# A change to a kernel

A Trainium2 kernel in raw Bass. Each change is traced through the code before it is run; then its result is given, and at the end why.

## The inputs

The reference program's inputs, by name, type and shape:

~~~text
L0_attn_hidden_states: float32 [8, 256, 256]
L0_attn_wq: float32 [256, 2048]
L0_attn_wk: float32 [256, 512]
L0_attn_wv: float32 [256, 512]
L0_attn_wo: float32 [2048, 256]
L0_attn_query_scale: float32 [128]
L0_attn_key_scale: float32 [128]
L0_ffn_Wg: float32 [8, 256, 256]
L0_ffn_Wu: float32 [8, 256, 256]
L0_ffn_Wd: float32 [8, 256, 256]
L0_ffn_Ga: float32 [2, 256, 64]
L0_ffn_Gb: float32 [2, 64, 256]
L0_ffn_Ua: float32 [2, 256, 64]
L0_ffn_Ub: float32 [2, 64, 256]
L0_ffn_Da: float32 [2, 256, 64]
L0_ffn_Db: float32 [2, 64, 256]
L0_ffn_Wr: float32 [256, 8]
L0_ffn_temperature: float32 [1]
L0_c: float32 [8, 256]
L0_wmod: float32 [256, 1536]
~~~

## The kernel

This version passes the check below. Parts that the changes do not touch are left out, as marked.

~~~python
from contextlib import ExitStack
import numpy as np
import concourse.bass as bass
from concourse import mybir
F32 = mybir.dt.float32
F32R = mybir.dt.float32r
ALU = mybir.AluOpType
ACT = mybir.ActivationFunctionType
AX_X = mybir.AxisListType.X
P = 128
B, S, E = 8, 256, 256
H, KV, D = 16, 4, 128
# ... lines 13 to 16 left out
TT = S // P
KT = E // P
NT = B * TT
SLOTS = H // 2
QKV = (2 * KV + H) * D
CHUNK = 512
CHUNKS = QKV // CHUNK
CENTER = 1.0 / np.e
LOWER, UPPER = 0.5 - float(np.log(4.0 / 3.0)), 0.5
SCALE = 1.0 / float(np.sqrt(D)) / CAP
ORDER = (NL, NL + 1, *range(NL), *range(NL + 2, NE))
LOW = {e: n for e, n in enumerate(ORDER) if n < NL}
# ... lines 29 to 47 stand in the diff
FIRST_OF = {e: min(m for m, tile in enumerate(TILES) if tile[0] == e) for e in range(NE)}
LAST_OF = {e: max(m for m, tile in enumerate(TILES) if tile[0] == e) for e in range(NE)}
SLOT_UP = {59: [0], 60: [1], 61: [2], 62: [3], 63: [4], 64: [5, 6], 65: [7]}
# ... lines 51 to 58 stand in the diff
SLOT_ROUTE |= {ROUTE_FROM[LATE - 1] + at: [(LATE - 1, n) for n in pieces] for at, pieces in
               {0: (0,), 2: (1, 2), 4: (3, 4), 5: (5, 6), 6: (7, 8), 7: (9, 10), 8: (11, 12)}.items()}
LATE_ROUTE = {2 * NEXT + 3: [0], 2 * NEXT + 4: [1, 2], 2 * NEXT + 5: [3, 4], 2 * NEXT + 6: [5, 6, 7], 2 * NEXT + 7: [8, 9, 10, 11, 12]}
LATE_ROUTE_EXP = {NEXT + 2: 0, NEXT + 3: 1}
LOW_STEPS = {NEXT + 1: [0, 1], NEXT + 2: [2], NEXT + 4: [3], NEXT + 5: [4, 5]}
EXPERT_STEPS = {FIRST_OF[e] - 2: [(e, 0), (e, 1), (e, 2)] for e in range(3, NE)}
EXPERT_STEPS |= {FIRST_OF[2] - 2: [(2, 0), (2, 1)], FIRST_OF[2] - 1: [(2, 2)]}
# ... lines 66 to 73 stand in the diff
    b, i = divmod(s, SLOTS)
    first = [(0, p) for p in FIRST_PROJ.get(s, ())]
    return first + [(b + later, p) for later, p in SLOT_PROJ[i] if 0 < b + later < B]
def turns_of(s):
# ... lines 78 to 83 stand in the diff
def second(s, place):
    b, i = divmod(s, SLOTS)
    return b - 1 if i == place and 1 <= b < B else None
def turn_list():
    order = [(("h", 0), 0)]
    for s in range(FIRST, LAST + 1):
# ... lines 90 to 108 left out
def last_with(kind, n):
    return max((g for g in range(n) if kind(g) == kind(n)), default=None)
def down_before(d):
    m, half = divmod(d, 2)
    return max((2 * w + half for w in range(m) if TILES[w][1] == TILES[m][1]), default=None)
def build(nc, a, out):
# ... lines 115 to 118 left out
    def sb(name, shape, dt=F32):
        offset = at[0]
        at[0] += -(-4 * int(np.prod(shape[1:])) // 32) * 32
        return place(name, shape, dt, offset)
    def ps(name, shape):
        return ctx.enter_context(nc.psum_tensor(name, shape, F32))
    def sem(name):
        return ctx.enter_context(nc.semaphore(name))
    with ctx:
# ... lines 128 to 130 left out
        powers = sb("powers", [P, 18])
# ... lines 132 to 141 left out
        kcol = sb("kcol", [P, 1])
        stats2 = sb("stats2", [P, TT, 6])
        stats = sb("stats", [P, TT, 6])
        mv = sb("mv", [P, TT, 2])
# ... lines 146 to 155 stand in the diff
        cT = sb("cT", [P, KT, B])
        scT = sb("scT", [P, KT, B])
        wo_at = at[0]
        wo_hi = sb("wo_hi", [P, H, E], F32R)
# ... lines 160 to 162 left out
        for par in (1, 0):
# ... lines 164 to 166 left out
            vaug[par] = sb(f"vaug{par}", [P, TT, KV, D + 1])
# ... lines 168 to 173 left out
        probs = sb("probs", [P, 2, 2 * 2 * S])
        o_rows = sb("o_rows", [P, TT, 2, D])
# ... lines 176 to 183 left out
        prod = sb("prod", [P, 2, 2, 4, D])
        rows_at = at[0]
        rows = sb("rows", [P, RING, 4, D])
        sq_at = at[0]
        sq = sb("sq", [P, 2, 4, D])
        h_hi = sb("h_hi", [P, KT, S], F32R)
        h_lo = sb("h_lo", [P, KT, S], F32R)
        cs_at = at[0]
        cs = sb("cs", [P, TT, 2, D])
# ... lines 193 to 218 left out
        def raw_w(c):
            kind, n = LOADS[c]
            return raw_p[:, n] if kind == "w" else raw_o[:, n % RAW_RING]
        wmod_sb = x_all[:, TT:TT + 6 * KT, :].rearrange("p (k j) e -> p k (j e)", k=KT)
        grow, gabs, gsgn, gfin = (spare[0:B, n, :] for n in range(4))
        gates_dram = nc.dram_tensor("gate_rows_dram", (B, 2 * E), F32, kind="Internal").ap()
        ps_proj = ps("ps_proj", [P, 2, 512])
        ps_turn = ps("ps_turn", [P, 2, 512])
        ps_s = ps("ps_s", [P, 2, 512])
        ps_o = ps("ps_o", [P, 512])
        ps_y = ps("ps_y", [P, 512])
        ps_g = [ps_proj[:, 0, :], ps_s[:, 0, :]]
        ps_u = [ps_proj[:, 1, :], ps_s[:, 1, :]]
        ps_d = [ps_turn[:, 1, :], ps_o[:]]
        x_in = [sem("x_first"), sem("x_rest")]
        raw_in = [sem(f"raw_in{n}") for n in range(len(LOADS))]
        expert_in = [sem("expert_in0"), sem("expert_in1")]
# ... lines 236 to 241 stand in the diff
        low_in = sem("low_in")
        out_done = sem("out_done")
        silu_c = sem("silu_c")
        mod_cols = sem("mod_cols")
# ... lines 246 to 264 left out
        proj_ready = sem("proj_ready")
        square_ready = sem("square_ready")
        summed = sem("summed")
        rotated = sem("rotated")
# ... lines 269 to 274 stand in the diff
        v_ready = sem("v_ready")
        k_hi = sem("k_hi")
        k_split = sem("k_split")
        q_hi = sem("q_hi")
# ... lines 279 to 330 left out
        def _(sp):
# ... lines 332 to 352 left out
            def gate(b):
                sp.dma_start(gates_a[:, b % 2, :], gates_dram[b, 0:E].unsqueeze(0).broadcast_to([P, E])).then_inc(gates_in[b % 2], 16)
# ... lines 355 to 363 left out
            sp.wait_ge(h2_split, 1 + max(BATCH_OF_H2.index(b) for b in (4, 5)))
# ... lines 365 to 372 left out
            sp.dma_start(gates_b[:], gates_dram[:, E:2 * E].unsqueeze(0).broadcast_to([P, B, E])).then_inc(gates_b_in, 16)
# ... lines 374 to 384 left out
        def _(pe):
            def three(dst, hi, lo, w_h, w_l, first, last):
                pe.matmul(dst, hi, w_h, start=first, stop=False, skip_group_check=True)
                pe.matmul(dst, hi, w_l, start=False, stop=False, skip_group_check=True)
                return pe.matmul(dst, lo, w_h, start=False, stop=last, skip_group_check=True)
            def modulation_columns(dst, blocks):
                for j, block_of in enumerate(blocks):
                    for et in range(KT):
                        for k in range(KT):
                            at = block_of * E + et * P
                            mm = pe.matmul(dst[:, (2 * j + et) * B:(2 * j + et + 1) * B], wmod_sb[:, k, at:at + P],
                                           scT[:, k, :], start=(j == 0 and et == 0 and k == 0), stop=(k == KT - 1),
                                           skip_group_check=True)
                mm.then_inc(mod_cols, 1)
            def bank_free(n, bank):
# ... lines 400 to 402 left out
                kind, *of = key
                if kind == "h":
                    pe.wait_ge(h_split, of[0] + 1)
                elif kind == "h2":
                    pe.wait_ge(h2_mod, 2 * of[0] + 2)
                elif kind == "l":
                    pe.wait_ge(logits_read, of[0] + 1)
                elif kind == "o":
# ... lines 411 to 413 left out
                else:
                    pe.wait_ge(q_split, NQ * of[0] + of[1] - TT + 1)
# ... lines 416 to 425 left out
            def turn_rows(b, r):
                bank = bank_of(("r", b, r))
                bank_free(TURN[("r", b, r)], bank)
                pe.wait_ge(rows_ready, NR * b + r + 1)
                for i in range(4):
                    mm = pe.transpose(ps_turn[:, bank, i * P:(i + 1) * P], rows[:, (NR * b + r) % RING, i, :], ident[:])
                mm.then_inc(rope_turned, 1)
            def turn_o(s):
                bank = bank_of(("o", s))
                bank_free(TURN[("o", s)], bank)
                pe.wait_ge(o_rows_ready, TT * s + TT)
                for t in range(TT):
                    for h in range(2):
# ... lines 439 to 452 stand in the diff
                    pe.wait_ge(w_lo_done, LOADS.index(("w", c)) + 1)
                for k in range(KT):
                    mm = three(ps_proj[:, u % 2, :], h_hi[:, k, t * P:(t + 1) * P], h_lo[:, k, t * P:(t + 1) * P],
                               w_hi[:, c, k, :], w_lo[:, c, k, :], k == 0, k == KT - 1)
                mm.then_inc(proj_ready, 1)
            def scores(s):
                b, i = divmod(s, SLOTS)
                g, pair = divmod(i, 2)
                pe.wait_ge(q_split, NQ * b + 2 + 2 * g)
# ... lines 462 to 464 left out
                for t in range(TT):
                    q = slice(2 * pair, 2 * pair + 2)
                    mm = three(ps_s[:, t, :], kT_hi[b % 2][:, t, g, :], kT_lo[b % 2][:, t, g, :],
# ... lines 468 to 470 left out
            def weighted(s, t):
                b, i = divmod(s, SLOTS)
# ... lines 473 to 475 left out
                if i == 0:
                    pe.wait_ge(v_ready, TT * b + TT)
                if s == 0 and t == 0:
                    pe.wait_ge(mod_ready, 4)
                for h in range(2):
                    for k in range(TT):
                        at = (2 * k + h) * S + t * P
                        mm = pe.matmul(ps_o[:, h * (D + 1):(h + 1) * (D + 1)], probs[:, s % 2, at:at + P],
                                       vaug[b % 2][:, k, i // 2, :], start=(h == 0 and k == 0), stop=(k == TT - 1),
                                       skip_group_check=True)
                mm.then_inc(pv_ready, 1)
            def out_proj(s):
                b, pair = divmod(s, SLOTS)
# ... lines 489 to 491 left out
                if b == 0:
                    pe.wait_ge(w_lo_done, LOADS.index(("o", pair // 2)) + 1)
# ... lines 494 to 508 left out
            def router_logits(b):
# ... lines 510 to 513 left out
                for t in range(TT):
                    for k in range(KT):
                        mm = pe.matmul(ps_turn[:, bank, t * NE:(t + 1) * NE], h2f[b][:, k, t * P:(t + 1) * P], wr[:, k, :],
                                       start=(t == 0 and k == 0), stop=(k == KT - 1), skip_group_check=True)
                mm.then_inc(logits_ready, 1)
            def up(g):
                m, f = divmod(g, 2)
# ... lines 521 to 523 left out
                if e == 0:
                    pe.wait_ge(h2_split, 1 + max(BATCH_OF_H2.index(b) for b in (2 * n, 2 * n + 1)))
                pair = up_pair(g)
                if (was := last_with(up_pair, g)) is not None:
                    pe.wait_ge(mid_done, was + 1)
                elif pair == 0:
                    pe.wait_ge(rotated, NR * B)
# ... lines 531 to 537 left out
            def down(d):
                m, half = divmod(d, 2)
# ... lines 540 to 543 left out
                if (was := last_with(down_bank, d)) is not None:
                    pe.wait_ge(acc_done, 2 * was + 2)
# ... lines 546 to 561 left out
            def low_rank(i):
                e, m3 = divmod(i, 3)
# ... lines 564 to 570 left out
                for k in range(KT):
                    mm = pe.matmul((ps_y[:], ps_turn[:, 0, :])[i % 2][:, k * F:(k + 1) * F], lowA[:, e, m3, k * P:(k + 1) * P],
                                   lowB[:, e, m3, :], start=(k == 0), stop=True, skip_group_check=True)
                mm.then_inc(low_ready, 1)
            def slot(s):
                units, turns = units_of(s), turns_of(s)
# ... lines 577 to 580 left out
                if live(s - 1):
                    weighted(s - 1, 0)
                for bb, p in units[:1]:
                    project(bb, p)
                for g in SLOT_UP.get(s, ())[:1]:
# ... lines 586 to 596 stand in the diff
                if (b2 := second(s, 6)) is not None:
                    turn_h2(b2)
                if (b2 := second(s, 7)) is not None:
                    router_logits(b2)
# ... lines 601 to 603 left out
                    out_proj(s - 2)
                for g in SLOT_UP.get(s, ())[1:]:
                    up(g)
            def keep_busy(count):
# ... lines 608 to 614 stand in the diff
            turn_h(0)
            keep_busy(6)
            slot(FIRST)
            keep_busy(4)
            slot(FIRST + 1)
            pe.wait_ge(wmod_in[1], 16)
            modulation_columns(ps_o[:], (3, 4))
            for j, block_of in enumerate((2, 5)):
                for k in range(KT):
                    mm = pe.matmul(ps_y[0:B, j * E:(j + 1) * E], scT[:, k, :],
                                   wmod_sb[:, k, block_of * E:(block_of + 1) * E],
                                   start=(j == 0 and k == 0), stop=(k == KT - 1), skip_group_check=True)
            mm.then_inc(mod_rows, 1)
            for s in range(FIRST + 2, LAST + 1):
                if s <= 0:
                    keep_busy(4)
# ... lines 631 to 643 left out
            down(2 * len(TILES) - 1)
        @block.scalar
        def _(act):
            act.dma_start(cT[:], a["cT"]).then_inc(c_in, 16)
# ... lines 648 to 653 stand in the diff
                kind, n = LOADS[c]
                dst = w_hi[:, n] if kind == "w" else wo_hi[:, 4 * n:4 * n + 4, :].rearrange("p (k h) e -> p k (h e)", k=KT)
                act.wait_ge(raw_in[c], 16)
                if c >= CHUNKS:
                    act.wait_ge(w_lo_done, CHUNKS)
                act.activation(dst, raw_w(c), ACT.Copy).then_inc(w_hi_done, 1)
# ... lines 660 to 681 left out
            def h_head(b):
                act.wait_ge(h_mod, 2 * b + 2)
                if b:
                    act.wait_ge(proj_ready, NP * b)
                act.activation(h_hi[:].rearrange("p k s -> p (k s)"), ps_turn[:, bank_of(("h", b)), :], ACT.Copy).then_inc(h_hi_done, 1)
# ... lines 687 to 694 stand in the diff
                        act.wait_ge(prologue_done, 3)
# ... lines 696 to 704 stand in the diff
                act.wait_ge(rope_turned, NR * b + r + 1)
                if b == 0:
                    act.wait_ge(prologue_done, 1)
                if b >= 2:
                    act.wait_ge(scores_ready, SLOTS * (b - 1))
                act.activation(kT_hi[b % 2][:, r], ps_turn[:, bank, :].rearrange("p (h q) -> p h q", h=KV), ACT.Copy,
                               scale=kcol[:, 0:1]).then_inc(k_hi, 1)
            def q_head(b, r):
                kind, g, t = ROT[r]
                bank = bank_of(("r", b, r))
                act.wait_ge(rope_turned, NR * b + r + 1)
                if (group := 4 * b + g) >= 2:
                    act.wait_ge(scores_ready, 2 * group - 2)
                act.activation(qT_hi[g % 2][:, :, t * P:(t + 1) * P], ps_turn[:, bank, :].rearrange("p (h q) -> p h q", h=4),
                               ACT.Copy).then_inc(q_hi, 1)
            def turned(b, r):
                if ROT[r][0] == "k":
                    k_head(b, r)
                else:
                    q_head(b, r)
            def soft(s):
# ... lines 726 to 732 stand in the diff
            def expo(s):
                act.wait_ge(tanh_done, TT * s + TT)
                if s >= 2:
                    act.wait_ge(pv_ready, TT * (s - 1))
                act.activation(probs[:, s % 2, :], ps_s[:].rearrange("p k n -> p (k n)"), ACT.Exp, scale=CAP).then_inc(exp_done, 1)
            def o_head(s):
                bank = bank_of(("o", s))
                act.wait_ge(o_turned, s + 1)
                act.activation(oT_hi[:].rearrange("p t h q -> p (t h q)"), ps_turn[:, bank, :], ACT.Copy).then_inc(o_hi, 1)
            def modulate2(b):
                bank = bank_of(("h2", b))
                act.wait_ge(h2_turned, b + 1)
                if b == 0:
                    act.wait_ge(mod_ready, 4)
                for k in range(KT):
                    act.activation(h2f[b][:, k, :], ps_turn[:, bank, k * S:(k + 1) * S], ACT.Identity,
# ... lines 749 to 755 stand in the diff
                if e in LOW:
                    act.wait_ge(we_added, 3 * LOW[e] + m3 + 1)
                else:
                    act.wait_ge(expert_in[e % 2], 16 * (e // 2 + 1))
                if e == 0:
                    act.wait_ge(pv_ready, TT * SLOTS * (B - 1))
                elif e == 1:
                    act.wait_ge(proj_ready, NP * B)
# ... lines 764 to 767 left out
                act.activation(we_hi[e % 2][:, sl, :], raw_e[:, e % 2, sl, :], ACT.Copy).then_inc(we_hi_done, 1)
# ... lines 769 to 777 left out
            def mid_head(g):
                m, f = divmod(g, 2)
# ... lines 780 to 782 left out
                act.activation(mid_hi[:, m % 2, f, :], mid[:, f, :], ACT.Copy, scale=0.5 if g < SMOOTH else 1.0).then_inc(mid_hi_done, 1)
# ... lines 784 to 791 left out
            def slot(s):
                units, turns = units_of(s), turns_of(s)
                if live(s):
                    soft(s)
                if live(s - 2):
                    o_head(s - 2)
                if live(s):
# ... lines 799 to 809 stand in the diff
                if s % SLOTS == 1 and 0 <= s < ALL - SLOTS:
                    norm_rows(s // SLOTS + 1)
                if (b2 := second(s, 4)) is not None:
                    second_rows(b2)
# ... lines 814 to 816 left out
                if (b2 := second(s, 6)) is not None:
                    modulate2(b2)
                for b2 in SLOT_H2.get(s, ()):
                    h2_head(b2)
                for e, m3 in SLOT_EXPERT.get(s, ()):
                    split_e(e, m3)
# ... lines 823 to 829 stand in the diff
                    gate_of(g)
                    mid_head(g)
            def columns(n, src):
                cols = src[:, 0:4 * B].rearrange("p (j b) -> p b j", b=B)
                act.wait_ge(mod_cols, n + 1)
                act.activation(modc[:, :, 4 * n:4 * n + 2], cols[:, :, 0:2], ACT.Copy).then_inc(mod_ready, 1)
                act.activation(modc[:, :, 4 * n + 2:4 * n + 4], cols[:, :, 2:4], ACT.Copy, bias=1.0).then_inc(mod_ready, 1)
            columns(0, ps_s[:, 0, :])
            act.wait_ge(mod_ready, 2)
# ... lines 839 to 844 stand in the diff
            act.wait_ge(mod_rows, 1)
            act.activation(grow, ps_y[0:B, :], ACT.Copy).then_inc(gate_rows, 1)
            for s in range(FIRST + 2, LAST + 1):
                slot(s)
# ... lines 849 to 864 left out
        def _(dve):
            def norm_stats(b):
                dve.wait_ge(x_in[0] if b == 0 else x_in[1], 16)
                if b:
                    dve.wait_ge(ln_rstd, b)
                for t in range(TT):
                    dve.bn_stats(stats[:, t, :], x_all[:, TT * b + t, :]).then_inc(ln_dve, 1)
                dve.wait_ge(ln_dve, 4 * b + 2)
                if b:
                    dve.wait_ge(ln_done, 2 * b)
                for t in range(TT):
                    dve.bn_aggr(mv[:, t, :], stats[:, t, :]).then_inc(ln_dve, 1)
# ... lines 877 to 881 left out
            def head_w(c):
                kind, n = LOADS[c]
                dve.wait_ge(raw_in[c], 16)
                dve.tensor_copy(w_hi[:, n], raw_w(c)).then_inc(w_first, 1)
            def split_w(c):
                kind, n = LOADS[c]
                lo, hi = (w_lo[:, n], w_hi[:, n]) if kind == "w" else (
                    v[:, 4 * n:4 * n + 4, :].rearrange("p (k h) e -> p k (h e)", k=KT) for v in (wo_lo, wo_hi))
                dve.wait_ge(w_hi_done, c) if c else dve.wait_ge(w_first, 1)
                dve.tensor_tensor(lo, raw_w(c), hi, ALU.subtract).then_inc(w_lo_done, 1)
            def h_tail(b):
                dve.wait_ge(h_hi_done, b + 1)
# ... lines 894 to 924 stand in the diff
                src = ps_turn[:, bank, :].rearrange("p (h q) -> p h q", h=4)
                if kind == "k":
                    dve.wait_ge(k_hi, TT * b + r + 1)
                    dve.scalar_tensor_tensor(kT_lo[b % 2][:, r], src, kcol[:, 0:1], kT_hi[b % 2][:, r],
                                             ALU.mult, ALU.subtract).then_inc(k_split, 1)
                else:
                    q = slice(t * P, (t + 1) * P)
                    dve.wait_ge(q_hi, NQ * b + r - TT + 1)
                    dve.tensor_tensor(qT_lo[g % 2][:, :, q], src, qT_hi[g % 2][:, :, q], ALU.subtract).then_inc(q_split, 1)
            def normalise(s, t):
                o = ps_o[:, 0:2 * (D + 1)].rearrange("p (h d) -> p h d", h=2)
                dve.wait_ge(pv_ready, TT * s + t + 1)
                dve.reciprocal(rden[:, t, :], o[:, :, D]).then_inc(rden_done, 1)
# ... lines 938 to 940 left out
                dve.tensor_tensor(o_rows[:, t], o[:, :, 0:D], rden[:, t, :].unsqueeze(2).broadcast_to([P, 2, D]),
# ... lines 942 to 947 left out
            def residual(b):
                dve.wait_ge(gates_in[b % 2], 16 * (b // 2 + 1))
                dve.wait_ge(y_ready, b + 1)
                ga = gates_a[:, b % 2, :].unsqueeze(1).broadcast_to([P, TT, E])
# ... lines 952 to 954 left out
                dve.tensor_tensor(xb, y, xb, ALU.add).then_inc(x_updated, 1)
# ... lines 956 to 963 left out
            def gate_values():
# ... lines 965 to 968 left out
                dve.tensor_scalar(gsgn, gsgn, -1.0, None, ALU.add).then_inc(gate_rows, 1)
# ... lines 970 to 976 left out
            def h2_tail(b):
                cols = slice(b % 2 * S, (b % 2 + 1) * S)
                dve.wait_ge(h2_hi_done, 1 + BATCH_OF_H2.index(b))
                dve.tensor_tensor(h2_lo[b // 2][:, :, cols], h2f[b][:], h2_hi[b // 2][:, :, cols], ALU.subtract).then_inc(h2_split, 1)
            def fold(i):
                low, m3 = divmod(i, 3)
# ... lines 983 to 986 left out
                dve.tensor_tensor(raw_e[:, e % 2, sl, :], (ps_y[:], ps_turn[:, 0, :])[i % 2].rearrange("p (k f) -> p k f", k=2),
                                  raw_e[:, e % 2, sl, :], ALU.add).then_inc(we_added, 1)
# ... lines 989 to 992 left out
            def product(g):
# ... lines 994 to 998 left out
                if g < SMOOTH:
                    dve.scalar_tensor_tensor(mid[:, f, :], silu[:, f, :], 1.0, ps_g[pair], ALU.add, ALU.mult).then_inc(smooth_done, 1)
# ... lines 1001 to 1004 left out
            def mid_tail(g):
                m, f = divmod(g, 2)
# ... lines 1007 to 1012 left out
            def accumulate(d):
                m, half = divmod(d, 2)
# ... lines 1015 to 1022 left out
                for t in range(2):
# ... lines 1024 to 1026 left out
                    if e == NE - 1:
# ... lines 1028 to 1031 left out
                        if n == LATE:
                            dve.wait_ge(acc_done, 2 * d + t + 1)
                            dve.tensor_tensor(acc[n][:, at_t, :], acc[n][:, at_t, :], part[:, half, t, :], ALU.add).then_inc(last_add, 1)
                    elif (was := down_before(d)) is None:
                        dve.tensor_scalar(acc[n][:, at_t, :], src, w, None, ALU.mult).then_inc(acc_done, 1)
                    else:
                        dve.wait_ge(acc_done, 2 * was + t + 1)
                        dve.scalar_tensor_tensor(acc[n][:, at_t, :], src, w, acc[n][:, at_t, :], ALU.mult, ALU.add).then_inc(acc_done, 1)
            count = [0]
            def route(g, piece):
# ... lines 1042 to 1047 left out
                def per_tile(v):
                    return r_s[:, v, :].unsqueeze(2).broadcast_to([P, 4, NE])
                fb_j = r_fb[:].unsqueeze(2).broadcast_to([P, 4, NE, NE])
                fb_e = r_fb[:].unsqueeze(3).broadcast_to([P, 4, NE, NE])
                if piece == 0:
                    dve.wait_ge(small_in, 48)
                    dve.wait_ge(logits_read, 2 * g + 2)
                    step(dve.reciprocal(r_s[:, 0, 0:1], temp[:]))
                    step(dve.tensor_scalar(r_a[:], logits, r_s[:, 0, 0:1], -80.0, ALU.mult, ALU.max))
                elif piece == 1:
                    dve.wait_ge(router_act, 3 * g + 1)
                    step(dve.tensor_scalar(r_c[:], r_b[:], 1.0, None, ALU.add))
                    step(dve.reciprocal(r_a[:], r_c[:]))
                    step(dve.tensor_scalar(r_b[:], r_a[:], -CENTER, None, ALU.add))
# ... lines 1062 to 1065 left out
                elif piece == 3:
                    dve.wait_ge(router_act, 3 * g + 3)
                    step(dve.tensor_tensor(r_b[:], r_w[:], wf, ALU.mult))
                    step(dve.tensor_reduce(r_s[:, 1, :], r_b[:], AX_X, ALU.add))
# ... lines 1070 to 1076 left out
                elif piece == 6:
                    step(dve.tensor_tensor(eq[:], eq[:], tri[:].unsqueeze(1).broadcast_to([P, 4, NE, NE]), ALU.mult))
                elif piece == 7:
                    step(dve.tensor_tensor(gt[:], gt[:], eq[:], ALU.add))
                elif piece == 8:
                    step(dve.tensor_reduce(r_a[:], gt[:], AX_X, ALU.add))
                    step(dve.scalar_tensor_tensor(r_c[:], r_a[:], 1.5, r_fb[:], ALU.is_lt, ALU.mult))
                elif piece == 9:
                    step(dve.tensor_reduce(r_s[:, 3, :], r_c[:], AX_X, ALU.add))
                    step(dve.tensor_scalar(r_s[:, 4, :], r_s[:, 3, :], 1e-8, None, ALU.max))
                    step(dve.reciprocal(r_s[:, 5, :], r_s[:, 4, :]))
                elif piece == 10:
                    step(dve.tensor_tensor(r_s[:, 6, :], r_s[:, 5, :], r_s[:, 2, :], ALU.mult))
                    step(dve.tensor_tensor(r_a[:], r_c[:], per_tile(6), ALU.mult))
                    step(dve.tensor_tensor(r_c[:], r_a[:], r_b[:], ALU.add))
                elif piece == 11:
                    step(dve.tensor_reduce(r_s[:, 1, :], r_c[:], AX_X, ALU.add))
                    step(dve.tensor_scalar(r_s[:, 3, :], r_s[:, 1, :], 1e-8, None, ALU.max))
                else:
                    step(dve.reciprocal(r_s[:, 4, :], r_s[:, 3, :]))
                    step(dve.tensor_tensor(wf, r_c[:], per_tile(4), ALU.mult))
            def slot(s, pending):
                b, i = divmod(s, SLOTS)
                units, turns = units_of(s), turns_of(s)
                if i == 2 and 1 <= b <= B:
# ... lines 1102 to 1126 stand in the diff
                if turns_h(s):
                    h_tail(b + 1)
                if i == 2 and 1 <= b <= B:
                    statistics(b - 1)
                if i == 3 and b >= 1:
# ... lines 1132 to 1137 stand in the diff
                    if (e, m3) in ((0, 0), (0, 1)):
                        split_first(m3)
                for b2 in SLOT_H2.get(s, ()):
                    h2_tail(b2)
# ... lines 1142 to 1149 left out
            norm_stats(0)
# ... lines 1151 to 1153 left out
            dve.memset(vaug[0][:, :, :, D:D + 1], 1.0).then_inc(prologue_done, 1)
            dve.memset(vaug[1][:, :, :, D:D + 1], 1.0).then_inc(prologue_done, 1)
            head_w(0)
            split_w(0)
            h_tail(0)
            split_w(1)
            pending = []
            for s in range(FIRST, LAST + 1):
# ... lines 1162 to 1190 left out
        def _(pool):
            def inv_std(b):
                pool.wait_ge(ln_dve, 4 * b + 4)
                if b:
                    pool.wait_ge(ln_done, 2 * b)
                pool.tensor_tensor(veps[:], mv[:, :, 1], powers[:, 8:8 + TT], ALU.add).then_inc(veps_done, 1)
                pool.wait_ge(veps_done, b + 1)
                if b == 0:
                    pool.tensor_tensor(rstd[:], veps[:], powers[:, 4:4 + TT], ALU.pow).then_inc(ln_rstd, 1)
                    return
                pool.tensor_tensor(minus[:], mv[:, :, 0], powers[:, 16:16 + TT], ALU.mult).then_inc(ln_minus, 1)
                pool.tensor_tensor(rstd[:], veps[:], powers[:, 4:4 + TT], ALU.pow).then_inc(ln_pow, 1)
                pool.wait_ge(ln_minus, b)
                pool.wait_ge(ln_pow, b)
                pool.tensor_tensor(shift[:], minus[:], rstd[:], ALU.mult).then_inc(ln_rstd, 1)
            def inv_std2(b):
                of = slice(TT * b, TT * b + TT)
                pool.wait_ge(x2_aggr, TT * b + TT)
                pool.tensor_tensor(veps2[:, of], mv2[:, of, 1], powers[:, 8:8 + TT], ALU.add).then_inc(ln2_veps, 1)
                pool.wait_ge(ln2_veps, b + 1)
                pool.tensor_tensor(shift2[:, of], mv2[:, of, 0], powers[:, 16:16 + TT], ALU.mult).then_inc(ln2_minus, 1)
                pool.tensor_tensor(rstd2[:, of], veps2[:, of], powers[:, 4:4 + TT], ALU.pow).then_inc(ln2_pow, 1)
                pool.wait_ge(ln2_minus, b + 1)
# ... lines 1214 to 1246 stand in the diff
                pool.wait_ge(exp_done, s + 1)
                late, early = cross[0][:, :, P:S], cross[1][:, :, 0:P]
                pool.affine_select(late, late, pattern=[[0, 2], [-1, P]], base=0, channel_multiplier=1,
                                   compare_op=ALU.is_ge, fill=zero).then_inc(masked, 1)
# ... lines 1251 to 1257 left out
            def last_part(n):
                for half in range(2):
# ... lines 1260 to 1263 left out
                    pool.tensor_tensor(acc[n][:, sl, :], acc[n][:, sl, :], part[:, half], ALU.add).then_inc(final_add, 1)
            def rest_of_output(n):
# ... lines 1266 to 1268 left out
                for half in range(2):
                    sl = slice(2 * half, 2 * half + 2)
                    gb = gates_b[:, 2 * n + half, :].unsqueeze(1).broadcast_to([P, TT, E])
                    pool.tensor_tensor(acc[n][:, sl, :], acc[n][:, sl, :], gb, ALU.mult).then_inc(base_mul, 1)
                    pool.wait_ge(base_mul, 2 * n + half + 1)
                    pool.tensor_tensor(acc[n][:, sl, :], acc[n][:, sl, :], x_all[:, 4 * n + 2 * half:4 * n + 2 * half + 2, :],
                                       ALU.add).then_inc(base_done, 1)
# ... lines 1276 to 1294 stand in the diff
                return units[1:]
            pool.memset(probs[:, 0, 0:P], 0.0).then_inc(zeroed, 1)
            zero = pool.to_reg(0.0)
            pool.wait_ge(powers_in, 16)
            inv_std(0)
            pending = []
            for s in range(FIRST, LAST + 1):
# ... lines 1302 to 1311 left out
def tables():
    half = D // 2
# ... lines 1314 to 1318 left out
    powers = np.empty((P, 16 + TT), np.float32)
    powers[:, :4], powers[:, 4:8], powers[:, 8:12], powers[:, 12:16], powers[:, 16:] = 0.5, -0.5, LN_EPS, EPS, -1.0
    number = np.array(ORDER)
    tri = np.ascontiguousarray(np.broadcast_to((number[None, :] < number[:, None]).astype(np.float32), (P, NE, NE)))
    return {
        "cs": np.ascontiguousarray(np.stack([cos, sin], axis=1).reshape(TT, P, 2, D).transpose(1, 0, 2, 3)),
        "powers": powers, "tri": tri, "ident": np.eye(P, dtype=np.float32),
    }
def kernel(**inputs):
# ... lines 1328 to 1336 left out
    arrays = {
# ... lines 1338 to 1347 left out
        "temp": np.broadcast_to(v["ffn_temperature"].reshape(1, 1), (P, 1)),
# ... lines 1349 to 1352 left out
    aps = {n[3:]: nc.dram_tensor(n, x.shape, mybir.dt.from_np(x.dtype), kind="ExternalInput").ap() for n, x in arrays.items()}
    out = nc.dram_tensor("out", (P, NT, E), F32, kind="ExternalOutput").ap()
# ... lines 1355 to 1357 left out
~~~

## The check

Each version is built for the chip and then run in the instruction-level simulator with its race detector on. The run must end, and the outputs must be finite and agree with the reference within bounds. A version can fail by a data race, a semaphore race, a deadlock, NaN or inf, wrong values, a read of memory that it has not written, or a refusal by the build. The simulator fills memory that was never written with NaN and refuses most reads of bytes that still belong to an earlier tile.

## Change 1, to the kernel above

~~~diff
--- before.py
+++ after.py
@@ -29,19 +29,23 @@
 WK, WQ, WV = 0, (1, 2, 4, 5), 3
 PROJ = [("k", 0, 0), ("k", 0, 1), ("q", 0, 0), ("q", 0, 1), ("v", 0, 0), ("q", 1, 0),
         ("q", 1, 1), ("v", 0, 1), ("q", 2, 0), ("q", 2, 1), ("q", 3, 0), ("q", 3, 1)]
+PROJ_FIRST = [("k", 0, 0), ("k", 0, 1), ("q", 0, 0), ("q", 0, 1), ("v", 0, 0), ("v", 0, 1),
+              ("q", 1, 0), ("q", 1, 1), ("q", 2, 0), ("q", 2, 1), ("q", 3, 0), ("q", 3, 1)]
 NP = len(PROJ)
 ROT = [u for u in PROJ if u[0] != "v"]
 NR = len(ROT)
 NQ = NR - TT
 RING = 4
+NORMS = 4
 SLOT_PROJ = [[(0, 8)], [(0, 9), (0, 10)], [(0, 11)], [(1, 0), (1, 1)], [(1, 2)], [(1, 3), (1, 4)], [(1, 5)], [(1, 6), (1, 7)]]
 SLOT_TURN = [[(0, 5)], [(0, 6)], [(0, 7)], [(0, 8), (0, 9)], [(1, 0)], [(1, 1), (1, 2)], [(1, 3)], [(1, 4)]]
 ALL = B * SLOTS
 FIRST, LAST = -3, ALL + 1
 FIRST_PROJ = {-3: (0, 1), -2: (2, 3), -1: (4, 5), 0: (6, 7), 1: (8, 9), 2: (10, 11)}
-FIRST_TURN = {-2: (0, 1), -1: (2, 3), 0: (4,), 1: (5,), 2: (6, 7), 3: (8, 9)}
+FIRST_TURN = {-2: (0, 1), -1: (2, 3), 1: (4, 5), 2: (6, 7), 3: (8, 9)}
+FIRST_NORM = [2, 3, 0, 1]
 LOADS = [("w", 0), ("w", 1), ("w", 3), ("w", 2), ("w", 4), ("w", 5), ("o", 0), ("o", 1), ("o", 2), ("o", 3)]
-SLOT_SPLIT = {-3: [2], -2: [3], -1: [4], 0: [5], 1: [6], 3: [7], 5: [8], 7: [9]}
+SLOT_SPLIT = {-3: [2], -2: [3], -1: [4], 1: [5], 2: [6], 3: [7], 5: [8], 7: [9]}
 RAW_RING = 3
 LATE = NT // 4 - 1
 TILES = [(e, n) for e in range(2) for n in range(LATE)] + [(0, LATE), (1, LATE)] + [(e, n) for e in range(2, NE) for n in range(NT // 4)]
@@ -51,8 +55,9 @@
 SLOT_DOWN = {61: [0], 62: [1], 63: [2], 64: [3], 65: [4, 5]}
 NEXT = 4
 SMOOTH = 14
-SLOT_H2 = {56: [0], 57: [1], 59: [2, 4], 60: [3, 5], 63: [6]}
-SLOT_EXPERT = {57: [(0, 0)], 58: [(0, 1)], 60: [(0, 2)], 62: [(1, 0), (1, 1)], 63: [(1, 2)]}
+SLOT_H2 = {52: [0], 53: [1], 55: [2], 56: [3], 59: [4], 60: [5], 63: [6]}
+H2_AFTER = [2, 4, 7, 8]
+SLOT_EXPERT = {57: [(0, 0), (0, 1)], 60: [(0, 2)], 62: [(1, 0), (1, 1)], 63: [(1, 2)]}
 ROUTE_FROM = {g: 16 * g + 24 for g in range(LATE)}
 SLOT_ROUTE = {ROUTE_FROM[g] + at: [(g, n)] for g in range(LATE - 1) for n, at in enumerate((0, 2, 3, 5, 6, 7, 8, 9, 10, 11, 12, 13, 14))}
 SLOT_ROUTE_EXP = {ROUTE_FROM[g] + at: (g, n) for g in range(LATE) for n, at in enumerate((1, 3 if g == LATE - 1 else 4))}
@@ -66,8 +71,12 @@
 STEPS = 27
 BATCH_OF_H2 = [b for s in sorted(SLOT_H2) for b in SLOT_H2[s]] + [B - 1]
 SHARED = 60
-def rot_of(p):
-    return ROT.index(PROJ[p])
+def unit(b, p):
+    return PROJ[p] if b else PROJ_FIRST[p]
+def rot_of(b, p):
+    return ROT.index(unit(b, p))
+def norm_at(n):
+    return FIRST_NORM.index(n) if n < len(FIRST_NORM) else n
 def live(s):
     return 0 <= s < ALL
 def units_of(s):
@@ -78,6 +87,8 @@
     b, i = divmod(s, SLOTS)
     first = [(0, r) for r in FIRST_TURN.get(s, ())]
     return first + [(b + later, r) for later, r in SLOT_TURN[i] if 0 < b + later < B]
+def ahead(s):
+    return 2 if s == 1 else 1
 def turns_h(s):
     b, i = divmod(s, SLOTS)
     return i == 2 and 0 <= b < B - 1
@@ -146,10 +157,10 @@
         first = sb("first", [P, 4, TT])
         veps, rstd, minus, shift = (first[:, n, :] for n in range(4))
         shift2 = sb("shift2", [P, NT])
-        ssq = sb("ssq", [P, 2, 4])
-        root = sb("root", [P, 2, 4])
-        roote = sb("roote", [P, 2, 4])
-        rnorm = sb("rnorm", [P, 2, 4])
+        ssq = sb("ssq", [P, NORMS, 4])
+        root = sb("root", [P, NORMS, 4])
+        roote = sb("roote", [P, NORMS, 4])
+        rnorm = sb("rnorm", [P, NORMS, 4])
         knorm = sb("knorm", [P, 2, TT, 4])
         rden = sb("rden", [P, TT, 2])
         qks = sb("qks", [P, 2])
@@ -236,6 +247,7 @@
         wmod_in = [sem("wmod_first"), sem("wmod_rest")]
         ident_in = sem("ident_in")
         zeroed = sem("zeroed")
+        zeros_rounded = sem("zeros_rounded")
         powers_in = sem("powers_in")
         cs_in = sem("cs_in")
         qks_in = sem("qks_in")
@@ -269,6 +281,7 @@
         root_ready = sem("root_ready")
         eps_added = sem("eps_added")
         rnorm_ready = sem("rnorm_ready")
+        knorm_ready = sem("knorm_ready")
         rot_sum = sem("rot_sum")
         rows_ready = sem("rows_ready")
         rope_turned = sem("rope_turned")
@@ -439,14 +452,16 @@
                         mm = pe.transpose(ps_turn[:, bank, (2 * t + h) * P:(2 * t + h + 1) * P], o_rows[:, t, h, :], ident[:])
                 mm.then_inc(o_turned, 1)
             def project(b, p):
-                kind, g, t = PROJ[p]
+                kind, g, t = unit(b, p)
                 u = NP * b + p
                 if u >= 2:
                     b2, p2 = divmod(u - 2, NP)
-                    if PROJ[p2][0] == "v":
-                        pe.wait_ge(v_ready, TT * b2 + PROJ[p2][2] + 1)
+                    if unit(b2, p2)[0] == "v":
+                        pe.wait_ge(v_ready, TT * b2 + unit(b2, p2)[2] + 1)
                     else:
-                        pe.wait_ge(rotated, NR * b2 + rot_of(p2) + 1)
+                        pe.wait_ge(rotated, NR * b2 + rot_of(b2, p2) + 1)
+                        if b2 == 0:
+                            pe.wait_ge(square_ready, rot_of(b2, p2) + 1)
                 pe.wait_ge(h_split, b + 1)
                 c = WK if kind == "k" else WV if kind == "v" else WQ[g]
                 if b == 0:
@@ -586,11 +601,11 @@
                     up(g)
                 if live(s - 1):
                     weighted(s - 1, 1)
-                for bb, r in turns[:1]:
+                for bb, r in turns[:ahead(s)]:
                     turn_rows(bb, r)
                 for bb, p in units[1:]:
                     project(bb, p)
-                for bb, r in turns[1:]:
+                for bb, r in turns[ahead(s):]:
                     turn_rows(bb, r)
                 if turns_h(s):
                     turn_h(s // SLOTS + 1)
@@ -608,7 +623,10 @@
                 for _ in range(count):
                     pe.matmul(ps_s[:, 1, 0:P], probs[:, 0, 0:P], probs[:, 0, 0:P], start=True, stop=True, skip_group_check=True)
             pe.wait_ge(zeroed, 1)
-            keep_busy(12)
+            keep_busy(8)
+            pe.wait_ge(zeros_rounded, 1)
+            for n in [P] * 12 + [P // 2] * 12:
+                pe.matmul(ps_s[:, 1, 0:n], h_hi[:, 0, 0:P], h_hi[:, 0, 0:n], start=True, stop=True, skip_group_check=True)
             pe.wait_ge(silu_c, 1)
             pe.wait_ge(wmod_in[0], 16)
             modulation_columns(ps_s[:, 0, :], (0, 1))
@@ -648,6 +666,8 @@
             act.dma_start(powers[:], a["powers"]).then_inc(powers_in, 16)
             act.dma_start(ident[:], a["ident"]).then_inc(ident_in, 16)
             act.dma_start(qks[:], a["qks"]).then_inc(qks_in, 16)
+            act.wait_ge(zeroed, 1)
+            act.activation(h_hi[:, 0, 0:P], probs[:, 0, 0:P], ACT.Copy).then_inc(zeros_rounded, 1)
             act.wait_ge(c_in, 16)
             act.activation(scT[:], cT[:], ACT.Silu).then_inc(silu_c, 1)
             def split_w(c):
@@ -687,8 +707,8 @@
             def square(b, p):
                 u = NP * b + p
                 act.wait_ge(proj_ready, u + 1)
-                if PROJ[p][0] == "v":
-                    t = PROJ[p][2]
+                if unit(b, p)[0] == "v":
+                    t = unit(b, p)[2]
                     if b >= 2:
                         act.wait_ge(pv_ready, TT * SLOTS * (b - 1))
                     if b == 0:
@@ -696,9 +716,17 @@
                     act.activation(vaug[b % 2][:, t, :, 0:D], ps_proj[:, u % 2, :].rearrange("p (h d) -> p h d", h=KV),
                                    ACT.Copy).then_inc(v_ready, 1)
                 else:
-                    n = NR * b + rot_of(p)
-                    if n >= 2:
-                        act.wait_ge(summed, n - 1)
+                    n = NR * b + rot_of(b, p)
+                    if b == 0:
+                        if n >= NORMS:
+                            act.wait_ge(root_ready, norm_at(n - NORMS) + 1)
+                        for h in range(4):
+                            squared = act.activation(sq[:, n % 2, h, :], ps_proj[:, u % 2, h * D:(h + 1) * D], ACT.Square,
+                                                     accum_out=ssq[:, n % NORMS, h:h + 1])
+                        squared.then_inc(square_ready, 1)
+                        return
+                    if n >= NR + 2:
+                        act.wait_ge(summed, n - 1 - NR)
                     act.activation(sq[:, n % 2].rearrange("p h d -> p (h d)"), ps_proj[:, u % 2, :], ACT.Square).then_inc(square_ready, 1)
             def k_head(b, r):
                 bank = bank_of(("r", b, r))
@@ -726,7 +754,7 @@
                 b, i = divmod(s, SLOTS)
                 act.wait_ge(scores_ready, s + 1)
                 if i == 0:
-                    act.wait_ge(rnorm_ready, NR * b + TT)
+                    act.wait_ge(knorm_ready, TT * b + TT)
                 for t in range(TT):
                     act.activation(ps_s[:, t, :], ps_s[:, t, :], ACT.Tanh,
                                    scale=knorm[:, b % 2, t, i // 2:i // 2 + 1]).then_inc(tanh_done, 1)
@@ -749,7 +777,7 @@
                                    bias=modc[:, b, 4 + k:5 + k], scale=modc[:, b, 6 + k:7 + k]).then_inc(h2_mod, 1)
             def h2_head(b):
                 act.wait_ge(h2_mod, 2 * b + 2)
-                act.wait_ge(proj_ready, NP * (B - 1) + 8)
+                act.wait_ge(proj_ready, NP * (B - 1) + H2_AFTER[b // 2])
                 act.activation(h2_hi[b // 2][:, :, b % 2 * S:(b % 2 + 1) * S], h2f[b][:], ACT.Copy).then_inc(h2_hi_done, 1)
             def split_e(e, m3):
                 sl = slice(2 * m3, 2 * m3 + 2)
@@ -799,11 +827,11 @@
                     expo(s)
                 for bb, p in units[:1]:
                     square(bb, p)
-                for bb, r in turns[:1]:
+                for bb, r in turns[:ahead(s)]:
                     turned(bb, r)
                 for bb, p in units[1:]:
                     square(bb, p)
-                for bb, r in turns[1:]:
+                for bb, r in turns[ahead(s):]:
                     turned(bb, r)
                 for g in SLOT_UP.get(s, ())[:1]:
                     gate_of(g)
@@ -823,7 +851,8 @@
                 for g in SLOT_UP.get(s, ())[:1]:
                     mid_head(g)
                 for c in SLOT_SPLIT.get(s, ()):
-                    split_w(c)
+                    if s > FIRST:
+                        split_w(c)
                 if s in SLOT_ROUTE_EXP:
                     route(*SLOT_ROUTE_EXP[s])
                 for g in SLOT_UP.get(s, ())[1:]:
@@ -839,6 +868,7 @@
             modulate(0)
             h_head(0)
             split_w(1)
+            split_w(2)
             slot(FIRST)
             slot(FIRST + 1)
             columns(1, ps_o[:])
@@ -894,31 +924,33 @@
                 dve.tensor_tensor(h_lo[:].rearrange("p k s -> p (k s)"), ps_turn[:, bank_of(("h", b)), :],
                                   h_hi[:].rearrange("p k s -> p (k s)"), ALU.subtract).then_inc(h_split, 1)
             def rotate(b, p):
-                if PROJ[p][0] == "v":
+                if unit(b, p)[0] == "v":
                     return
-                n = NR * b + rot_of(p)
-                t = PROJ[p][2]
+                n = NR * b + rot_of(b, p)
+                t = unit(b, p)[2]
                 src = ps_proj[:, (NP * b + p) % 2, :].rearrange("p (h d) -> p h d", h=4).unsqueeze(1).broadcast_to([P, 2, 4, D])
                 if b == 0:
                     dve.wait_ge(cs_in, 16)
-                dve.wait_ge(square_ready, n + 1)
-                if n >= 2:
-                    dve.wait_ge(root_ready, n - 1)
-                dve.tensor_reduce(ssq[:, n % 2, :], sq[:, n % 2], AX_X, ALU.add).then_inc(summed, 1)
+                if b == 0:
+                    dve.wait_ge(proj_ready, p + 1)
+                else:
+                    dve.wait_ge(square_ready, n + 1)
+                    dve.wait_ge(root_ready, norm_at(n - NORMS) + 1)
+                    dve.tensor_reduce(ssq[:, n % NORMS, :], sq[:, n % 2], AX_X, ALU.add).then_inc(summed, 1)
                 if n >= 2:
                     dve.wait_ge(rows_ready, n - 1)
                 dve.tensor_tensor(prod[:, n % 2], src, cs[:, t].unsqueeze(2).broadcast_to([P, 2, 4, D]), ALU.mult).then_inc(rotated, 1)
             def inverse(b, p):
-                if PROJ[p][0] == "v":
+                if unit(b, p)[0] == "v":
                     return
-                n = NR * b + rot_of(p)
-                dve.wait_ge(eps_added, n + 1)
-                if PROJ[p][0] == "k":
+                n = NR * b + rot_of(b, p)
+                dve.wait_ge(eps_added, norm_at(n) + 1)
+                if unit(b, p)[0] == "k":
                     if b >= 2:
                         dve.wait_ge(tanh_done, TT * SLOTS * (b - 1))
-                    dve.reciprocal(knorm[:, b % 2, PROJ[p][2], :], roote[:, n % 2, :]).then_inc(rnorm_ready, 1)
-                else:
-                    dve.reciprocal(rnorm[:, n % 2, :], roote[:, n % 2, :]).then_inc(rnorm_ready, 1)
+                    dve.reciprocal(knorm[:, b % 2, unit(b, p)[2], :], roote[:, n % NORMS, :]).then_inc(knorm_ready, 1)
+                else:
+                    dve.reciprocal(rnorm[:, n % NORMS, :], roote[:, n % NORMS, :]).then_inc(rnorm_ready, 1)
             def turned_tail(b, r):
                 kind, g, t = ROT[r]
                 bank = bank_of(("r", b, r))
@@ -1102,25 +1134,33 @@
                     residual(b - 1)
                 if live(s - 1):
                     normalise(s - 1, 0)
+                if s == 1:
+                    norm_stats(1)
                 if live(s - 2):
                     o_tail(s - 2)
                 for bb, p in pending:
-                    inverse(bb, p)
+                    if s > FIRST + 1:
+                        inverse(bb, p)
                 for g, piece in SLOT_ROUTE.get(s, ()):
                     route(g, piece)
                 if live(s - 1):
                     normalise(s - 1, 1)
                 for bb, p in units[:1]:
                     rotate(bb, p)
-                for bb, r in turns[:1]:
-                    turned_tail(bb, r)
+                for bb, r in turns[:ahead(s)]:
+                    if s > FIRST + 1:
+                        turned_tail(bb, r)
                 for bb, p in units[:1]:
-                    inverse(bb, p)
+                    if s > FIRST:
+                        inverse(bb, p)
                 for bb, p in units[1:]:
                     rotate(bb, p)
-                for bb, r in turns[1:]:
+                if s == FIRST + 1:
+                    for bb, r in turns[:1]:
+                        turned_tail(bb, r)
+                for bb, r in turns[ahead(s):]:
                     turned_tail(bb, r)
-                if i == 0 and 0 <= b < B - 1:
+                if i == 0 and 0 < b < B - 1:
                     norm_stats(b + 1)
                 if (b2 := second(s, 7)) is not None:
                     read_logits(b2)
@@ -1132,6 +1172,9 @@
                     aggregate(b - 1)
                 for c in SLOT_SPLIT.get(s, ()):
                     split_w(c)
+                if s == FIRST + 2:
+                    for p in range(TT):
+                        inverse(0, p)
                 for g in SLOT_UP.get(s, ())[:1]:
                     product(g)
                 for e, m3 in SLOT_EXPERT.get(s, ()):
@@ -1214,33 +1257,40 @@
                 pool.wait_ge(ln2_pow, b + 1)
                 pool.tensor_tensor(shift2[:, of], shift2[:, of], rstd2[:, of], ALU.mult).then_inc(ln2_rstd, 1)
             def norm_of(b, p):
-                if PROJ[p][0] == "v":
+                if unit(b, p)[0] == "v":
                     return
-                n = NR * b + rot_of(p)
-                pool.wait_ge(summed, n + 1)
-                if n >= 2:
-                    pool.wait_ge(rnorm_ready, n - 1)
-                pool.tensor_tensor(root[:, n % 2, :], ssq[:, n % 2, :], powers[:, 0:4], ALU.pow).then_inc(root_ready, 1)
-                pool.wait_ge(root_ready, n + 1)
-                pool.tensor_tensor(roote[:, n % 2, :], root[:, n % 2, :], powers[:, 12:16], ALU.add).then_inc(eps_added, 1)
+                n = NR * b + rot_of(b, p)
+                if b == 0:
+                    pool.wait_ge(square_ready, n + 1)
+                else:
+                    pool.wait_ge(summed, n + 1 - NR)
+                if n >= NORMS:
+                    was, r = divmod(n - NORMS, NR)
+                    if ROT[r][0] == "k":
+                        pool.wait_ge(knorm_ready, TT * was + r + 1)
+                    else:
+                        pool.wait_ge(rnorm_ready, NQ * was + r - TT + 1)
+                pool.tensor_tensor(root[:, n % NORMS, :], ssq[:, n % NORMS, :], powers[:, 0:4], ALU.pow).then_inc(root_ready, 1)
+                pool.wait_ge(root_ready, norm_at(n) + 1)
+                pool.tensor_tensor(roote[:, n % NORMS, :], root[:, n % NORMS, :], powers[:, 12:16], ALU.add).then_inc(eps_added, 1)
             def unit_rows(b, p):
-                if PROJ[p][0] == "v":
+                if unit(b, p)[0] == "v":
                     return
-                n = NR * b + rot_of(p)
+                n = NR * b + rot_of(b, p)
                 turned = prod[:, n % 2, 1].rearrange("p h (a d) -> p h a d", a=2)[:, :, ::-1, :]
                 whole = prod[:, n % 2, 0].rearrange("p h (a d) -> p h a d", a=2)
                 pool.wait_ge(rotated, n + 1)
-                if PROJ[p][0] == "k":
+                if unit(b, p)[0] == "k":
                     if n >= RING:
                         pool.wait_ge(rope_turned, n + 1 - RING)
                     pool.tensor_tensor(rows[:, n % RING].rearrange("p h (a d) -> p h a d", a=2), whole, turned, ALU.add).then_inc(rows_ready, 1)
                     return
                 pool.tensor_tensor(whole, whole, turned, ALU.add).then_inc(rot_sum, 1)
-                pool.wait_ge(rot_sum, NQ * b + rot_of(p) - TT + 1)
-                pool.wait_ge(rnorm_ready, n + 1)
+                pool.wait_ge(rot_sum, NQ * b + rot_of(b, p) - TT + 1)
+                pool.wait_ge(rnorm_ready, NQ * b + rot_of(b, p) - TT + 1)
                 if n >= RING:
                     pool.wait_ge(rope_turned, n + 1 - RING)
-                pool.tensor_tensor(rows[:, n % RING], prod[:, n % 2, 0], rnorm[:, n % 2, :].unsqueeze(2).broadcast_to([P, 4, D]),
+                pool.tensor_tensor(rows[:, n % RING], prod[:, n % 2, 0], rnorm[:, n % NORMS, :].unsqueeze(2).broadcast_to([P, 4, D]),
                                    ALU.mult).then_inc(rows_ready, 1)
             def apply_mask(s):
                 cross = [probs[:, s % 2, at:at + 2 * S].rearrange("p (h q) -> p h q", h=2) for at in (0, 2 * S)]
@@ -1276,19 +1326,26 @@
             def slot(s, pending):
                 b, i = divmod(s, SLOTS)
                 units = units_of(s)
-                if i == 1 and 0 <= b < B - 1:
+                if i == 1 and 0 < b < B - 1:
                     inv_std(b + 1)
                 if (b2 := second(s, 4)) is not None:
                     inv_std2(b2)
                 for bb, p in pending:
                     unit_rows(bb, p)
+                if s == FIRST + 2:
+                    for p in range(TT):
+                        norm_of(0, p)
                 if live(s):
                     apply_mask(s)
                 for bb, p in units[:1]:
-                    norm_of(bb, p)
+                    if s > FIRST:
+                        norm_of(bb, p)
                     unit_rows(bb, p)
+                if s == 1:
+                    inv_std(1)
                 for bb, p in units[1:]:
-                    norm_of(bb, p)
+                    if s > FIRST:
+                        norm_of(bb, p)
                 for e, m3 in SLOT_EXPERT.get(s, ()):
                     if (e, m3) not in ((0, 0), (0, 1)):
                         split_e(e, m3)
~~~

### Trace

1. Hunks in order.
- Tables: PROJ_FIRST (batch 0 order), NORMS = 4, FIRST_TURN, FIRST_NORM, SLOT_SPLIT.
- SLOT_H2, H2_AFTER, SLOT_EXPERT; helpers `unit`, `rot_of(b, p)`, `norm_at`, `ahead`.
- ssq, root, roote, rnorm go from 2 to 4 places; semaphores zeros_rounded and knorm_ready are new.
- PE: `project` gains a square_ready wait, turns use `ahead`, and warm-up matmuls read h_hi.
- ACT: zeros into h_hi; batch 0 squares with `accum_out`; `soft` waits knorm_ready; h2_head threshold; split_w(2) moved.
- DVE: batch 0 `rotate` waits proj_ready in place of square_ready and root_ready; `inverse`, tails and norm_stats(1) moved.
- Pool: norm_of, unit_rows and inv_std(1) waits and places.

2. Space: four buffers of 2*4 floats become 4*4, or 32 bytes more each, 128 bytes per partition. Growth is small.

3. Is h_hi written before the warm-up reads it? `act.activation(h_hi[:, 0, 0:P], probs[:, 0, 0:P], ACT.Copy)` follows `act.wait_ge(zeroed, 1)`, and PE waits `zeros_rounded, 1`. The read is 128 columns, inside that write. h_head(0) rewrites h_hi after h_mod, which follows turn_h(0), itself behind the warm-up in PE order. MATMULs complete in order by the Trainium skill's TensorE page. The matmuls stay in bank ps_s[:, 1]. Aliases made in the omitted placement lines cannot be seen.

4. Semaphore numbering. ROT is k0, k1, q00, q01, q10... Batch 0 norm order on Pool:
- slot -3 has none;
- slot -2 does n=2 and n=3;
- slot -1 does n=0 and n=1;
- slot 0 does n=4 and n=5.
So root_ready and eps_added reach 1, 2, 3, 4 for n = 2, 3, 0, 1, and norm_at gives 0, 1, 2, 3. They match, and from n=4 norm_at is n.

5. Do the DVE inverses follow? Slot -2 does inverse(0,2) with eps_added 1. The `pending` inverse of k1 is skipped there. Slot -1 does inverse(0,3) with eps_added 2, then k0 and k1 with 3 and 4. Each runs once. rnorm_ready now counts q only: n=2 gives 1, and unit_rows waits 0+2-2+1 = 1. For n=10, norm_of uses divmod(6,10) = (0,6) and waits 5, the count of n=6. For n=14, divmod(10,10) = (1,0) and knorm_ready 3. Both name the right event.

6. Deadlock in slot -2?
- PE: project(0,2) waits rotated 1 and square_ready 1, turn 0 waits rows_ready 1, project(0,3) waits 2 and 2, turn 1 waits rows_ready 2.
- Pool: unit_rows(k1), norm_of(q00), unit_rows(q00), which needs rnorm_ready 1.
- DVE: rotate(0,2), inverse(0,2), rotate(0,3) with rows_ready 2, tail 0, tail 1.
- ACT: square, k_head 0, square, k_head 1.
No cycle. k rows need no norm, and kcol is separate.

7. Slots -1 to 3. Slot -1: unit_rows(q01) needs rnorm_ready 2, which DVE gives first; rope turns 2 and 3 follow. In slot 0 the soft wait `knorm_ready` 2 was met at the end of DVE's slot -1. Slot 1: PE turns 4 and 5 precede project(0,9); rows 5 comes from Pool's pending unit, and DVE does tails 4 and 5 before rotate(0,9), as ACT does. Slot 2: unit n=8 waits rope_turned 5, met in slot 1. Slot 3: n=10 waits 7, from slot 2. q_split reaches 4 before group 1's scores in slot 2, 6 before slot 4, 8 before slot 6.

8. Rings. Batch 0 square n=4 writes ssq[0] after root_ready 3, which is n=0's pow; n=5 waits 4; n=6 waits 1, n=2's. Batch 1 reduce n=10 waits root_ready 7. sq n=12 waits summed 1, and summed starts at n=10, so `n - 1 - NR` fits. rnorm[n % 4] is rewritten after rotate(n) waited for rows_ready n-1, past n-4. Only the fourth square increments; the PSUM page calls the ScalarE queue strict FIFO, so the earlier three are behind it. sq writes of n and n+2 are separated by PE's square_ready waits.

9. ps_proj reuse: does a batch 0 project overwrite a bank still being squared? rotated no longer implies the square, but `pe.wait_ge(square_ready, rot_of(b2, p2) + 1)` covers it: u=4 waits 3, u=5 waits 4, u=8 waits 5, u=12 waits 9. v units at p=4 and p=5 give v_ready 1 and 2 for p=6 and p=7. Batch 1's rotate waits square_ready itself.

10. Now two readers of one bank. In batch 0 `dve.wait_ge(proj_ready, p + 1)` lets rotate read ps_proj[u % 2] while ACT squares the same bank. Both only read. The Trainium skill's PSUM page says reads by two engines on one bank and quadrant collide on silicon. Nothing printed orders them. Whether the check flags read against read is not shown; no bytes change, so values in the simulator stay right.

11. Weight splits. project(0,4) needs w 3, LOADS index 2, split in slot -3. Index 3 comes in slot -2 for slot 0, index 4 in -1 for slot 1, and index 5 in slot 1 for slot 2. split_w(2) on ACT runs once, since `if s > FIRST` skips it. Index 6 splits in slot 2; out_proj(0) comes at PE's end of slot 2, after all that DVE and ACT need from PE there.

12. norm_stats(1) runs at DVE slot 1; inv_std(1) follows Pool's first unit of slot 1; norm_rows(1) comes late in ACT's slot 1. Pool waits there on squares 7 and 8 and exp_done 2, all earlier on ACT. No cycle. `0 < b` removes the old calls, so batch 1 is normalised once.

13. h2 thresholds 2, 4, 7, 8 equal the last uses of chunk 0 (k), chunk 1 (p3), chunk 2 (p6), chunk 3 (p7) in PROJ. That fits h2_hi[n] over chunk n, but the placement lines are omitted. Batch 7 p0 and p1 run in slot 51, p3 in 53, p6 and p7 in 55; h2 slots 52, 53, 55, 56, 59, 60 come after. BATCH_OF_H2 is 0..7, and waits derive from it. Expert (0,1) in slot 57 waits pv_ready 112, met in slot 56.

14. Weighing: counts, rings and order hold. The riskiest new access is the paired read of ps_proj in batch 0. Its overwrite is closed by the new square_ready wait in `project`; the read against read stays open as a bank conflict and is the main risk. A pass is the likelier forecast, B the alternative.

Verdict before the run: it passes the check (chance of passing: 64 in 100).

### Result

The version failed with a data race.

~~~text
PsumBankConflict: PSUM bank conflict (core 0): Activation READ(ps_proj) and the earlier DVE READ(ps_proj) both use PSUM bank 0, partitions 0-31, and nothing orders them: the earlier instruction is DVE instruction #14 and engine Activation is only synchronized with DVE instructions through #12.
Prior Instruction I-7908 : DVE TensorTensor wait:S[proj_ready]>=1 out=[dt.float32@prod_102_set:[[2048, 128], [1, 1024]]] in=[dt.float32@ps_proj_set:[[1024, 128], [0, 2], [1, 512]], dt.float32@cs_107_set:[[512, 128], [128, 2], [0, 4], [1, 128]]] op=AluOpType.mult  update:S[rotated]++1
Current Instruction I-6173 : ACT Activation wait:S[proj_ready]>=1 out=[dt.float32@sq_104_set:[[1024, 128], [1, 128]], dt.float32@ssq_73_set:[[16, 128], [1, 1]]] in=[dt.float32@ps_proj_set:[[1024, 128], [1, 128]], 0, 1, 0] func=ActivationFunctionType.Square 
~~~

## Trying a fix

Step 10 found this fault: ACT's batch 0 `Square` and DVE's `rotated` multiply both wait only `proj_ready` 1 and read ps_proj bank 0, DVE #14 being uncovered. The repair must order each pair; DVE waiting `square_ready` n + 1 does so and leaves `accum_out` and the rings alone.

~~~diff
--- before.py
+++ after.py
@@ -933,5 +933,5 @@
                     dve.wait_ge(cs_in, 16)
                 if b == 0:
-                    dve.wait_ge(proj_ready, p + 1)
+                    dve.wait_ge(square_ready, n + 1)
                 else:
                     dve.wait_ge(square_ready, n + 1)
~~~

In PROJ_FIRST order n rises with p, so `square_ready` n + 1 means that the fourth square of that unit is done, and ACT's own `proj_ready` wait carries the projection. ACT never waits for the rotate of the same unit, and in slots -2 and 1 its heads before the second square need only earlier rows. No deadlock is seen. A second fault in the change, perhaps through omitted placements, is the main risk; a pass is likelier. Chance of passing: 80 in 100.

The patched version passed the check.

The run confirms that the ordered pair satisfies the check; the patched version was not run on a chip. The patch cures the fault. It gives up every batch 0 `rotate` that could start before its square, k units included, and leaves PE's `square_ready` wait implied by `rotated`. The cause's "both wait only" is false for DVE, which first runs `dve.wait_ge(cs_in, 16)`; that wait does not order it against ACT. The forecast names omitted placements as a risk without guessing at them.

## Why change 1 failed

The rule comes from the Trainium skill's PSUM page: two different engines in one bank and 32-partition quadrant at once collide, a ScalarE read against a VectorE read included. Before the change, `dve.wait_ge(square_ready, n + 1)` put every rotate behind its square; it left batch 0 together with the reduction that moved into ACT's accumulator.

On a chip. That page measured error 1004 and mostly wrong data for colliding readers. This kernel on a chip is not run, but one semaphore value releases both reads, so overlap is likely.

The trace in hindsight. Step 10 found the exact pair: "Nothing printed orders them", and it cited the rule that two engines' reads collide. It then left the matter with "Whether the check flags read against read is not shown", and argued that values stay right because no bytes change. Step 14 turned that into a forecast of a pass. The check's description names data races but not PSUM bank conflicts; the cited page, however, lists reads against reads among the collisions, so an unordered pair should have been forecast as a failure. Unchanged bytes do not matter to a conflict check, and on silicon the page says that the readers themselves mostly get wrong data.

Step 9 is right about overwriting, but its wait on PE orders only the next matmul behind the square and says nothing about the two readers. Its counts recompute correctly: 3, 4, 5 and 9 for u = 4, 5, 8 and 12. Root_ready 3 for n = 4 and 7 for n = 10, in step 8, also hold, and the patched version keeps them.

To carry over. When a change drops a wait between two engines that access one PSUM bank and quadrant, check that the two accesses are still ordered, even where both only read.
